# A change to a kernel

A Trainium2 kernel in Tile for eight cores. Each change is traced through the code before it is run; then its result is given, and at the end why.

## The inputs

From the reference program:

~~~python
kernel_name = 'mk_conv_preact_d4_conv_nchw32_r4_824ed0'
~~~

The reference program's inputs, by name, type and shape, before any split over the cores:

~~~text
x: bfloat16 [16, 32, 64, 64]
L0_conv_weights_r: bfloat16 [4, 32, 32, 8, 16]
L0_conv_weights_i: bfloat16 [4, 32, 32, 8, 16]
L1_conv_gain: bfloat16 [1, 6]
L2_conv_weight: bfloat16 [32, 32, 5, 5]
L3_conv_weights: bfloat16 [32, 32, 64, 64]
~~~

## The kernel

This version passes the check below. Parts that the changes do not touch are left out, as marked.

~~~python
import numpy as np
import ml_dtypes
from concourse import mybir
from concourse.libnrt import PhysicalAddress, get_dma_mask_from_physical, logical_to_physical_core_id
BF = mybir.dt.bfloat16
FP = mybir.dt.float32
ALU = mybir.AluOpType
ACT = mybir.ActivationFunctionType
AX = mybir.AxisListType
GROUPS = [list(range(8))]
ALL = ("core_a", "core_b", "hbm")
def input_shard_spec():
    return {
        "x": (ALL, None, None, None),
        "L0_conv_weights_r": (None, None, None, None, ALL),
        "L0_conv_weights_i": (None, None, None, None, ALL),
        "L3_conv_weights": (ALL, None, None, None),
    }
def make_consts():
    C, F = {}, {}
    n = np.arange(64)
    th = 2*np.pi*np.outer(n, n)/64
    cos, sin = np.cos(th), np.sin(th)
    e2 = np.eye(2)
    kxs = list(range(14)) + list(range(50, 64))
    def fwd(halves, extra, order, dc):
        blk = {"r": cos, "-r": -cos, "i": -sin, "-i": sin}
        cols = []
        for a in range(2):
            for k in zip(*halves):
                for kk in k:
                    cols += [blk[order[a][0]][kk], blk[order[a][1]][kk]]
        if extra is not None:
            for a in range(2):
                cols += [blk[order[a][0]][extra], blk[order[a][1]][extra]]
        m = np.array(cols).T
        w = m.shape[1] + (2 if dc else 0)
        out = np.zeros((2, 64, 2, w))
        for p in range(2):
            out[p, :, p, :m.shape[1]] = m
            if dc:
                out[p, :, p, -1] = 0.5
                out[1-p, :, p, -1] = -0.5
        return out.reshape(128, 2*w)
    xo = (("i", "r"), ("-r", "i"))
# ... lines 46 to 60 left out
    def fin(cr, ci):
        K = cr.shape[0]
        out = np.zeros((2, 2, 2, 2, K, 2, 64))
        for gb in range(2):
            for p in range(2):
                out[0, gb, gb, p, :, p] = cr
                out[1, gb, gb, p, :, p] = ci
        return np.concatenate(list(out.reshape(4, 4*K, 128)), 1)
# ... lines 69 to 90 left out
    C["sob"] = np.tile(np.concatenate([sm, df], 1)/32, (2, 1))
# ... lines 92 to 119 left out
    P, NB = 8, 6
# ... lines 121 to 127 left out
    hf = (r >= 0.6).astype(np.float32)
    wk = w[:, fr][:, :, fr]
    hk = hf[fr][:, fr]
    F["mw"] = np.repeat(np.tile(np.transpose(wk, (2, 0, 1)), (8, 1, 1)), 2, 0).reshape(128, 48)
    F["hf"] = np.repeat(np.tile(0.5*hk.T, (8, 1)), 2, 0)
    F["gm"] = (np.arange(128)[:, None] % 32 // 2 == np.arange(16)[None]) * 1.0
    C["ones"] = np.ones((128, 1))
    F["sg"] = np.where(np.arange(128) // 32 % 2 == 0, -1.0, 1.0)[:, None]
    F["bm"] = np.tile(np.eye(2), (64, 1))
    F["avf"] = np.full((128, 128), 1/8192)
    C["b2n"] = -np.sqrt(8)*C["b2"]
    F["sob1"] = np.tile(-C["sob"].sum(0, keepdims=True), (128, 1))
    return C, F
FIRST = ("f0", "avg", "c0", "s0", "c0z", "on0", "fk", "ones")
SECOND = ("k1", "k2", "ident", "e0r", "e0i", "g0")
def kernel(tc, ins, outs):
    nc = tc.nc
    x, out = ins["x"], outs[0]
    C, F = make_consts()
    V, S, T, G = nc.vector, nc.scalar, nc.tensor, nc.gpsimd
    with tc.sbuf_pool(name="sb", bufs=1) as sb, \
# ... lines 149 to 151 left out
        mm, tp = T.matmul, T.transpose
        pid = nc.partition_id()
        def ps():
            return pp.tile([128, 512], FP, name="ps", tag="ps")
        def psb():
            return pp.tile([128, 1024], BF, name="ps", tag="ps")
        def psk():
            return pk.tile([128, 512], FP, name="pk", tag="pk")
        turn = [0]
        def evac(o, i):
            turn[0] += 1
            if turn[0] % 2:
                V.tensor_copy(o, i)
            else:
                S.copy(o, i)
        x0 = sb.tile([128, 16, 2, 64], BF, name="x0")
        xv = x.rearrange("b (g p) h w -> p h g b w", p=2)
        for b in range(2):
            for p in range(2):
                (nc.sync if p else nc.scalar).dma_start(out=x0[64 * p:64 * p + 64, :, b], in_=xv[p][:, :, b])
        K = {}
        def load_consts(names, tag, eng):
            mats = []
            for n in names:
                m = np.zeros((128, C[n].shape[1]), np.float32)
                m[:C[n].shape[0]] = C[n]
                mats.append(m)
            arr = np.concatenate(mats, 1).astype(ml_dtypes.bfloat16)
            d = nc.inline_tensor(arr, name="cst_" + tag)
            t = sb.tile([128, arr.shape[1]], BF, name="cs_" + tag)
            ld = eng.dma_start(out=t[:], in_=d[:, :])
            o = 0
            for n in names:
                K[n] = t[:, o:o + C[n].shape[1]]
                o += C[n].shape[1]
            return ld
        load_consts(FIRST, "a", nc.sync)
        fp = np.concatenate([F["q"], F["mw"], F["hf"], F["gm"], F["sg"], F["bm"], F["avf"], -F["sg"], F["sob1"]], 1).astype(np.float32)
        fd = nc.inline_tensor(fp, name="cst_f")
        ft = sb.tile([128, fp.shape[1]], FP, name="cs_f")
        nc.sync.dma_start(out=ft[:], in_=fd[:, :])
        Q, MW, HF, GM, SG = ft[:, 0:128], ft[:, 128:176], ft[:, 176:184], ft[:, 184:200], ft[:, 200:201]
        SOB1 = ft[:, 332:460]
        BM, AVF, SG2 = ft[:, 201:203], ft[:, 203:331], ft[:, 331:332]
        W0 = sb.tile([128, 2, 2, 32, 16], BF, name="W0")
        for hf in range(2):
            bs = slice(0, 4, 3) if hf == 0 else slice(1, 3)
            wr = ins["L0_conv_weights_r"][bs].rearrange("b i o x y -> i b (o x y)")
            wi = ins["L0_conv_weights_i"][bs].rearrange("b i o x y -> i b (o x y)")
            for row, ver, w in ((0, 0, wi), (0, 1, wr), (1, 0, wr), (1, 1, wi)):
                lo = hf * 64 + row * 32
                nc.sync.dma_start(out=W0[lo:lo + 32, :, ver].rearrange("i b o z -> i b (o z)"), in_=w)
        Wk = sb.tile([128, 32, 2, 64], BF, name="Wk")
        wv = ins["L3_conv_weights"].rearrange("(a b) c h w -> a h b c w", a=2)
# ... lines 206 to 210 left out
        V2 = sb.tile([128, 32, 8, 5], BF, name="V2")
        G.memset(V2[:], 0.0)
        gn = sb.tile([128, 6], BF, name="gn")
        nc.sync.dma_start(out=gn[:], in_=ins["L1_conv_gain"][0:1, :].to_broadcast([128, 6]))
        def late_loads(after):
            loads = [load_consts(tuple(n for n in C if n not in FIRST + SECOND), "c", nc.sync)]
            cw = ins["L2_conv_weight"].rearrange("o c u v -> c o (u v)")
            for hr in range(4):
                loads.append(nc.sync.dma_start(
                    out=V2[32 * hr:32 * hr + 32, :, hr:hr + 5, :].rearrange("c o u v -> c o (u v)"), in_=cw))
            for i in loads:
                tc.add_manual_dep(i.ins, after.ins.name,
                                  mybir.DependencyInfo(mybir.DependencyClass.Sync, mybir.DependencyReason.DATA),
                                  reason="leave the DMA queues to the exchange before it")
        wu = sb.tile([128, 512], BF, name="wu")
        V.memset(wu[:], 0.0)
        wq = sb.tile([128, 1], FP, name="wq")
        S.activation(wq[:], wu[:, 0:1], ACT.Sqrt)
        def busy(n):
            p = psk()
            for _ in range(n):
                mm(p[:], lhsT=wu[:, 0:128], rhs=wu[:], start=True, stop=True)
        W0c = sb.tile([128, 14, 2, 2, 32], BF, name="W0c")
        KB = sb.tile([128, 16, 8, 2, 2, 8, 4], BF, name="KB", tag="big")
        KN = sb.tile([128, 8, 2, 2, 8, 4], BF, name="KN")
# ... lines 236 to 239 left out
        def relay0():
            for bd, lo, n in ((0, 0, 6), (1, 6, 8)):
                o = W0c[:, lo:lo + n].rearrange("p k y v o -> p v o k y")
                i = W0[:, bd, :, :, 0:2 * n].rearrange("p v o (k y) -> p v o k y", y=2)
                V.tensor_scalar(o[:, 0], i[:, 0], SG, None, ALU.mult)
                last = V.tensor_copy(o[:, 1], i[:, 1])
            return last
        Ks = sb.tile([128, 8, 17, 8, 4], BF, name="Ks")
        G.memset(Ks[64:128, :, 16].rearrange("p s w o -> p s (w o)"), 0.0)
        X3 = sb.tile([128, 8, 2, 17, 8], BF, name="X3")
        G.memset(X3[64:128, :, :, 16], 0.0)
        kturn = [0]
        def kevac(o, i, eng):
            kturn[0] += 1
            if eng == "V" or (eng is None and kturn[0] % 2):
                V.tensor_copy(o, i)
            else:
                S.copy(o, i)
        YK = sb.tile([128, 2, 132, 32], BF, name="YK", tag="k17")
        def kgen():
# ... lines 260 to 279 left out
        next(kit)
        def ksteps(n, eng=None):
            for _ in range(n):
                kit.send(eng)
        def a2a(dst, src):
            with tc.collective(replica_groups=GROUPS, shared_outs=[dst[:]], sems=1) as cc:
                (recv,) = cc.sems
                cc.remote_dma_broadcast_einops(dst[:], src[:], remote_sem=recv, rearrange="R p S f -> S p R f")
                cc.wait_inc(recv, 16, acquire=[dst[:]])
        def rstd(name, mean, e2, n, eps=1e-5):
            v = sb.tile([128, n], FP, name=name + "_v")
            V.tensor_tensor(v[:], mean, mean, ALU.mult)
            V.scalar_tensor_tensor(v[:], e2, eps, v[:], ALU.add, ALU.subtract)
            r = sb.tile([128, n], FP, name=name + "_r")
            S.activation(r[:], v[:], ACT.Sqrt)
            V.reciprocal(r[:], r[:])
            return r
        bw = lambda t: t.rearrange("p g (b w) -> p g b w", b=2)
        out_r = {}
        def rstd_c(name, ms):
            t = sb.tile([128, 4, 16], FP, name=name + "_t")
            V.tensor_tensor(t[:].rearrange("p (k b) g -> p k b g", k=2), ms[:].rearrange("p (k g b) -> p k b g", g=16, b=2),
                            GM.unsqueeze(1).unsqueeze(1).to_broadcast([128, 2, 2, 16]), ALU.mult)
            yield
            s = sb.tile([128, 4], FP, name=name + "_sel")
            V.tensor_reduce(s[:], t[:], AX.X, ALU.add)
            yield
            out_r[name] = rstd(name, s[:, 0:2], s[:, 2:4], 2)
        def stats_w(name, xt, sq):
            p = ps()
            for k, t in enumerate((xt, sq)):
                for hb in range(16):
                    mm(p[:, 2 * k:2 * k + 2], lhsT=t[:, 4 * hb:4 * hb + 4].rearrange("p h c -> p (h c)"),
                             rhs=K["on2"], start=hb == 0, stop=hb == 15)
            s = sb.tile([128, 4], FP, name=name + "_s")
            V.tensor_copy(s[:], p[:, 0:4])
            p2 = ps()
            mm(p2[:, 0:4], lhsT=Q, rhs=s[:], start=True, stop=True)
            ms = sb.tile([128, 4], FP, name=name + "_ms")
            V.tensor_copy(ms[:], p2[:, 0:4])
            return ms
        def stats1(p, xt, sq, gs):
            for k, t in enumerate((xt, sq)):
                for g in gs:
                    mm(p[:, 16 * k + g:16 * k + g + 1], lhsT=t[:, g], rhs=K["ones"], start=True, stop=True)
        x0f = x0[:].rearrange("p g b w -> p g (b w)")
        busy(7)
        sq0 = sb.tile([128, 16, 128], BF, name="sq0", tag="sq")
        Y0 = sb.tile([128, 114, 32], BF, name="Y0", tag="Y")
        pst = ps()
        def fwd(Y, xt, f, w, gs, eng):
            for g in gs:
                p = ps()
                mm(p[:, 0:2 * w], lhsT=xt[:, g], rhs=f, start=True, stop=True)
                o, i = Y[:, :, 2 * g:2 * g + 2].rearrange("p k c -> p c k"), p[:, 0:2 * w].rearrange("p (c k) -> p c k", c=2)
                if eng[g] == "V":
                    V.tensor_copy(o, i)
                else:
                    S.copy(o, i)
        def stat_mm(k, t, n):
            tv = bw(t)
            for a in range(n, n + 2):
                mm(pst[:, k * 256:(k + 1) * 256].rearrange("p (g b w) -> p g b w", g=16, b=2), lhsT=K["avg"],
                   rhs=tv[:, :, :, 8 * a:8 * a + 8], start=a == 0, stop=a == 7)
        e0 = "SSSVSVSVSVSVSVSS"
        for h in (0, 8):
            V.tensor_tensor(sq0[:, h:h + 8], x0f[:, h:h + 8], x0f[:, h:h + 8], ALU.mult)
        for g in range(10):
            fwd(Y0, x0f, K["f0"], 114, (g,), e0)
            if g < 8:
                stat_mm(g // 4, sq0[:] if g > 3 else x0f, g % 4 * 2)
        ms0 = sb.tile([128, 64], FP, name="ms0")
        V.tensor_reduce(ms0[:], pst[:].rearrange("p (k w) -> p k w", w=8), AX.X, ALU.add)
        c0 = rstd_c("n0", ms0)
        for g in range(10, 16):
            fwd(Y0, x0f, K["f0"], 114, (g,), e0)
            if g in (11, 13):
                next(c0)
        for _ in c0:
            pass
        r0 = out_r["n0"]
        X0 = sb.tile([128, 8, 2, 14, 2], BF, name="X0")
        p = ps()
        pv = p[:, 0:448].rearrange("p (k b y) -> p k b y", b=2, y=16)
        def lhs(Y, col, n):
            return Y[:, col:col + n].rearrange("p k c -> p (k c)")
        for kp in range(14):
# ... lines 367 to 373 left out
            else:
                mm(o, lhsT=lhs(Y0, 4 * kp, 4), rhs=K["c0"], start=True, stop=False)
                mm(o, lhsT=lhs(Y0, 56 + 4 * kp, 4), rhs=K["s0"], start=False, stop=True)
        for b in range(2):
            V.tensor_scalar(X0[:, :, b].rearrange("p s k y -> p k s y"),
                            pv[:, :, b].rearrange("p k (s y) -> p k s y", y=2), r0[:, b:b + 1], None, ALU.mult)
        X0r = sb.tile([128, 8, 56], BF, name="X0r")
        a2a(X0r, X0[:].rearrange("p s b k y -> p s (b k y)"))
        ksteps(2)
        late_loads(relay0())
        ksteps(9)
        xr = X0r[:].rearrange("p r (b k y) -> p (r b) k y", k=14, y=2)
        p = ps()
        pv0 = p[:, 0:448].rearrange("p (k y r) -> p k y r", k=14, y=2)
        w0v = W0c[:].rearrange("p k y v o -> p k y (v o)")
        for kp in range(14):
            for y in range(2):
                for hf in range(2):
                    lo = 64 * hf
                    mm(pv0[lo:lo + 64, kp, y],
                             lhsT=w0v[lo:lo + 64, kp, y],
                             rhs=xr[lo:lo + 64, :, kp, y], start=True, stop=True)
        P0 = sb.tile([128, 8, 2, 2, 14], BF, name="P0")
        for y in range(2):
            evac(P0[:, :, y].rearrange("p s b k -> p k s b"), pv0[:, :, y].rearrange("p k (s b) -> p k s b", b=2))
        D0 = sb.tile([128, 8, 56], BF, name="D0")
# ... lines 400 to 402 left out
        T0 = sb.tile([32, 2, 32, 2, 14], BF, name="T0")
        t0w = T0[:].rearrange("p r o a k -> p a (r o) k")
        for n, (k0, k1) in enumerate(((0, 4), (4, 8), (8, 11), (11, 14))):
            p = psb()
            for kp in range(k0, k1):
                tp(p[0:32, (kp - k0) * 128:(kp - k0 + 1) * 128], d0v[:, :, kp], K["ident"])
            pv = p[0:32, 0:128 * (k1 - k0)].rearrange("p (k a m) -> p a m k", a=2, m=64)
            for a in range(2):
                (S.copy if n % 2 else V.tensor_copy)(t0w[:, a, :, k0:k1], pv[:, a])
        busy(3)
        Vs = sb.tile([112, 8, 2, 128], BF, name="Vs")
        t0f = T0[:].rearrange("p r o a k -> p r (o a k)")
        for q0 in range(0, 8, 2):
            p = ps()
            for j in range(2):
                for r, e in ((0, "e0r"), (1, "e0i")):
                    mm(p[0:112, j * 256:(j + 1) * 256], lhsT=t0f[:, r, 112 * (q0 + j):112 * (q0 + j) + 112], rhs=K[e][0:32],
                             start=r == 0, stop=r == 1)
            evac(Vs[:, q0:q0 + 2].rearrange("p q r w -> p (q r w)"), p[0:112])
        x1 = sb.tile([128, 16, 128], BF, name="x1")
        x0q = x0[:].rearrange("p (q a) b w -> p a q w b", a=2)
        x1q = x1[:].rearrange("p (q a) (w b) -> p a q w b", a=2, b=2)
        pst = ps()
        sq1 = sb.tile([128, 16, 128], BF, name="sq1", tag="sq")
        for gb in range(2):
            for qh in range(2):
                p = ps()
                for r in range(2):
                    mm(p[:], lhsT=K["g0"][0:112, (2 * r + gb) * 128:(2 * r + gb + 1) * 128],
                             rhs=Vs[:, 4 * qh:4 * qh + 4, r], start=r == 0, stop=r == 1)
                V.tensor_tensor(x1q[:, gb, 4 * qh:4 * qh + 4], p[:].rearrange("p (q w b) -> p q w b", b=2, w=64),
                                x0q[:, gb, 4 * qh:4 * qh + 4], ALU.add)
                gs = slice(8 * qh + gb, 8 * qh + gb + 7, 2)
                S.activation(sq1[:, gs], x1[:, gs], ACT.Square)
                if (gb, qh) != (0, 0):
                    stats1(pst, x1, sq1, last)
                ksteps(1, "S")
                last = range(8 * qh + gb, 8 * qh + gb + 7, 2)
        busy(1)
        stats1(pst, x1, sq1, last)
        mt = sb.tile([128, 6, 8], FP, name="mt")
        V.tensor_tensor(mt[:], MW.rearrange("p (n k) -> p n k", k=8), gn[:].unsqueeze(2).to_broadcast([128, 6, 8]), ALU.mult)
        m0 = sb.tile([128, 8], FP, name="m0")
        V.tensor_reduce(m0[:], mt[:].rearrange("p n k -> p k n"), AX.X, ALU.add)
        V.tensor_scalar(m0[:], m0[:], 0.0, None, ALU.max)
        m1 = sb.tile([128, 8], FP, name="m1")
        V.tensor_tensor(m1[:], m0[:], HF, ALU.mult)
        sm1 = sb.tile([128, 2, 16, 2], FP, name="sm1")
        V.tensor_tensor(sm1[:], pst[:, 0:32].rearrange("p (k g) -> p k g", k=2).unsqueeze(3).to_broadcast([128, 2, 16, 2]),
                        BM.unsqueeze(1).unsqueeze(1).to_broadcast([128, 2, 16, 2]), ALU.mult)
        p = ps()
        mm(p[:, 0:64], lhsT=AVF, rhs=sm1[:].rearrange("p k g b -> p (k g b)"), start=True, stop=True)
        ksteps(3, "S")
        busy(4)
        ms1 = sb.tile([128, 64], FP, name="ms1")
        V.tensor_copy(ms1[:], p[:, 0:64])
        r1 = rstd("n1", ms1[:, 0:32], ms1[:, 32:64], 32)
        x1n = sb.tile([128, 16, 128], BF, name="x1n")
        wbv = lambda t, g, n: t[:, g:g + n].rearrange("p g (w b) -> p g w b", b=2)
        gb4 = lambda t, g, n: t[:, 2 * g:2 * g + 2 * n].rearrange("p (g b) -> p g b", b=2).unsqueeze(2).to_broadcast([128, n, 64, 2])
        def norm_v(g, n):
            V.tensor_tensor(wbv(x1n, g, n), wbv(x1, g, n), gb4(r1[:], g, n), ALU.mult)
        def norm_s(g):
            for b in range(2):
                k = 2 * g + b
                S.activation(x1n[:, g, b::2], x1[:, g, b::2], ACT.Copy, scale=r1[:, k:k + 1])
# ... lines 469 to 476 left out
        mrb = sb.tile([128, 16, 2], FP, name="mrb")
        V.tensor_tensor(mrb[:], ms1[:, 0:32].rearrange("p (g b) -> p g b", b=2), r1[:].rearrange("p (g b) -> p g b", b=2), ALU.mult)
        V.tensor_tensor(mrb[:], mrb[:], BM.unsqueeze(1).to_broadcast([128, 16, 2]), ALU.mult)
        mrs = sb.tile([128, 1], FP, name="mrs")
# ... lines 481 to 483 left out
        xm = sb.tile([128, 128], BF, name="xm")
        V.scalar_tensor_tensor(xm[:], SOB1, mrs[:], pe[:, 0:128], ALU.mult, ALU.add)
        mrg = sb.tile([128, 16], FP, name="mrg")
        V.tensor_reduce(mrg[:], mrb[:], AX.X, ALU.add)
        mrh = sb.tile([128, 2, 16], BF, name="mrh")
# ... lines 489 to 493 left out
        p1 = []
        for g0 in range(0, 16, 4):
# ... lines 496 to 499 left out
        A1 = sb.tile([128, 32, 64], BF, name="A1", tag="t1")
        def a1(k):
            S.copy(A1[:, 8 * k:8 * k + 8].rearrange("p c h -> p (c h)"), p1[k][:])
        ed = sb.tile([128, 128], FP, name="ed")
        S.activation(ed[:], p[:, 0:128], ACT.Square)
        a1(0)
        e2 = sb.tile([128, 64], FP, name="e2")
# ... lines 507 to 511 left out
        Sr = sb.tile([128, 8], FP, name="Sr")
        V.tensor_reduce(Sr[:], e2[:].rearrange("p (t a) -> p t a", a=8), AX.X, ALU.add)
        Srb = sb.tile([128, 8], BF, name="Srb")
        V.tensor_copy(Srb[:], Sr[:])
        Sx = sb.tile([128, 8, 8], BF, name="Sx")
# ... lines 517 to 522 left out
        A2 = sb.tile([128, 32, 64], BF, name="A2", tag="t2")
# ... lines 524 to 530 left out
        A2r = sb.tile([128, 16, 64], BF, name="A2r")
        for k in range(2):
            S.copy(A2r[:, 8 * k:8 * k + 8].rearrange("p c h -> p (c h)"), p2[2 + k][:])
        ksteps(2, "S")
        busy(4)
        mx = sb.tile([128, 4], FP, name="mx")
# ... lines 537 to 540 left out
        ee = sb.tile([128, 8], FP, name="ee")
        V.tensor_scalar(ee[:], p[:, 64:72], mx[:, 1:2], mx[:, 3:4], ALU.subtract, ALU.mult)
        Gm = sb.tile([128, 8, 8], FP, name="Gm")
# ... lines 544 to 546 left out
        Gb = sb.tile([128, 64], BF, name="Gb")
# ... lines 548 to 550 left out
        for k in range(2):
            V.tensor_tensor(A2[:, 8 * k:8 * k + 8], p2[k][:].rearrange("p (c h) -> p c h", h=64), gmf, ALU.mult)
        A3 = sb.tile([128, 16, 128], BF, name="A3", tag="t3")
        for g0 in (8, 12, 0, 4):
            p = ps()
            for j in range(4):
                g = g0 + j
                mm(p[:, 128 * j:128 * j + 128], lhsT=A2[:, 2 * g:2 * g + 2].rearrange("p c h -> p (c h)"), rhs=K["b3"], start=True, stop=True)
            S.copy(A3[:, g0:g0 + 4].rearrange("p g m -> p (g m)"), p[:])
        sq2 = sb.tile([128, 64, 32], BF, name="sq2", tag="sq")
        x2 = sb.tile([128, 68, 32], BF, name="x2")
        for g0 in (8, 12, 0, 4):
            p = ps()
            for j in range(4):
                g = g0 + j
                mm(p[:, 128 * j:128 * j + 128], lhsT=A3[:, g], rhs=K["b4"], start=True, stop=False)
                mm(p[:, 128 * j:128 * j + 128], lhsT=x1[:, g], rhs=K["idp"], start=False, stop=True)
            (V.tensor_copy if g0 % 8 else S.copy)(x2[:, 1:65, 2 * g0:2 * g0 + 8].rearrange("p h (g c) -> p g h c", c=2),
                                                  p[:].rearrange("p (g h c) -> p g h c", g=4, c=2))
            xs = x2[:, 1:65, 2 * g0:2 * g0 + 8]
            V.tensor_tensor(sq2[:, :, 2 * g0:2 * g0 + 8], xs, xs, ALU.mult)
        for d, s_ in ((0, 2), (65, 63), (66, 62), (67, 3)):
            G.tensor_copy(x2[:, d], x2[:, s_])
        ksteps(5, "S")
        ms2 = stats_w("n2", x2[:, 1:65], sq2[:])
        busy(2)
        r2 = rstd("n2", ms2[:, 0:2], ms2[:, 2:4], 2)
        nb2 = sb.tile([128, 2], FP, name="nb2")
        V.scalar_tensor_tensor(nb2[:], ms2[:, 0:2], -1.0, r2[:], ALU.mult, ALU.mult)
        X4 = sb.tile([128, 17, 68, 2], BF, name="X4")
        for i0 in range(0, 17, 3):
            n = min(3, 17 - i0)
            p = ps()
            for j in range(n):
                mm(p[:, 136 * j:136 * j + 136], lhsT=x2[:, 4 * (i0 + j):4 * (i0 + j) + 4].rearrange("p h c -> p (h c)"),
                         rhs=K["pad"], start=True, stop=True)
            pv = p[:, 0:136 * n].rearrange("p (i w b) -> p i w b", b=2, w=68)
            V.tensor_scalar(X4[:, i0:i0 + n, :, 0], pv[:, :, :, 0], r2[:, 0:1], nb2[:, 0:1], ALU.mult, ALU.add)
            S.activation(X4[:, i0:i0 + n, :, 1], pv[:, :, :, 1], ACT.Identity, bias=nb2[:, 1:2], scale=r2[:, 1:2])
        busy(2)
        sq3 = sb.tile([128, 32, 64], BF, name="sq3", tag="sq")
        Kr = sb.tile([128, 8, 17, 8, 4], BF, name="Kr")
        Kx = sb.tile([128, 8, 17, 8, 4], BF, name="Kx")
        def k_exchange():
            a2a(Kr[:].rearrange("p r k w m -> p r (k w m)"), Ks[:].rearrange("p s k w a -> p s (k w a)"))
            for lo in range(0, 128, 64):
                for i in range(2):
                    nc.sync.dma_start(out=Kx[lo + 32 * i:lo + 32 * i + 32].rearrange("p r k w m -> p (r k w m)"),
                                      in_=Kr[lo + 32 - 32 * i:lo + 64 - 32 * i].rearrange("p r k w m -> p (r k w m)"))
        def krelay(v, k, n):
            src = Kx if v else Kr
            for hf in range(2):
                ph = slice(64 * hf, 64 * hf + 64)
                if k == 16:
                    if hf:
                        continue
                    o, i = KN[ph, :, hf, v].rearrange("p w r m -> p r w m"), src[ph, :, 16]
                else:
                    o = KB[ph, k:k + n, :, hf, v].rearrange("p k w r m -> p r (k w) m")
                    i = src[ph, :, k:k + n].rearrange("p r k w m -> p r (k w) m")
                if v:
                    V.tensor_scalar(o, i, SG2[ph], None, ALU.mult)
                else:
                    G.tensor_copy(o, i)
        x3 = sb.tile([128, 32, 64], BF, name="x3")
        for h0 in range(0, 16, 4):
            p = ps()
            pv = p[:].rearrange("p (o h r) -> p o h r", h=4, r=4)
            for j in range(4):
                n = 0
                for dib in range(2):
                    for v in range(5):
                        mm(pv[:, :, j], lhsT=X4[:, h0 + j + dib, 4 - v:68 - v].rearrange("p w b -> p (w b)"),
                                 rhs=V2[:, :, 4 - 4 * dib:8 - 4 * dib, v], start=n == 0, stop=n == 9)
                        n += 1
            if h0 < 8:
                ksteps(8 if h0 else 7)
            if h0 == 4:
                k_exchange()
            o = x3[:, :, 4 * h0:4 * h0 + 16]
            V.tensor_tensor(o, p[:].rearrange("p (o h) -> p o h", h=16),
                            x2[:, 1 + 4 * h0:17 + 4 * h0].rearrange("p h c -> p c h"), ALU.add)
            V.tensor_tensor(sq3[:, :, 4 * h0:4 * h0 + 16], o, o, ALU.mult)
            if h0 == 4:
                krelay(0, 16, 1)
                krelay(0, 0, 8)
                krelay(0, 8, 8)
        x3h = sb.tile([128, 16, 128], BF, name="x3h")
# ... lines 639 to 644 left out
        pst = ps()
        sm3 = sb.tile([128, 64], FP, name="sm3")
        ms3 = sb.tile([128, 64], FP, name="ms3")
        Y3 = sb.tile([128, 134, 32], BF, name="Y3", tag="Y")
# ... lines 649 to 656 left out
        p3 = ps()
# ... lines 658 to 662 left out
        for g in range(10, 16):
            if g in (10, 12):
                next(c3)
            fwd(Y3, x3h, K["f3"], 134, (g,), e3)
        for _ in c3:
            pass
        r3 = out_r["n3"]
        for k0 in range(0, 17, 4):
            n = min(4, 17 - k0)
            p = ps()
            for j in range(n):
                kp = k0 + j
                o = p[:, 128 * j:128 * j + 128]
                if kp == 0:
                    mm(o[0:64], lhsT=lhs(Y3, 0, 2), rhs=K["c3z"], start=True, stop=False)
                    mm(o[0:64], lhsT=lhs(Y3, 132, 2), rhs=K["on3"], start=False, stop=False)
                    mm(o[0:64], lhsT=lhs(Y3, 64, 2), rhs=K["s3"], start=False, stop=True)
                    mm(o[64:128], lhsT=lhs(Y3, 2, 2), rhs=K["c3"], start=True, stop=False)
                    mm(o[64:128], lhsT=lhs(Y3, 66, 2), rhs=K["s3"], start=False, stop=True)
                elif kp == 16:
                    mm(o[0:64], lhsT=lhs(Y3, 128, 2), rhs=K["s3"], start=True, stop=False)
                    mm(o[0:64], lhsT=lhs(Y3, 130, 2), rhs=K["c3n"], start=False, stop=True)
                else:
                    mm(o, lhsT=lhs(Y3, 4 * kp, 4), rhs=K["c3"], start=True, stop=False)
                    mm(o, lhsT=lhs(Y3, 64 + 4 * kp, 4), rhs=K["s3"], start=False, stop=True)
            m = 64 if k0 == 16 else 128
            pv = p[0:m, 0:128 * n].rearrange("p (j b s k) -> p b s j k", b=2, s=8, k=8)
            V.tensor_scalar(X3[0:m, :, 0, k0:k0 + n], pv[:, 0], r3[0:m, 0:1], None, ALU.mult)
            S.activation(X3[0:m, :, 1, k0:k0 + n], pv[:, 1], ACT.Copy, scale=r3[0:m, 1:2])
        X3r = sb.tile([128, 8, 272], BF, name="X3r")
        a2a(X3r, X3[:].rearrange("p s b k w -> p s (b k w)"))
        krelay(1, 16, 1)
        for k in range(0, 16, 8):
            krelay(1, k, 8)
        busy(8)
        xr3 = X3r[:].rearrange("p r (b k w) -> p (r b) k w", k=17, w=8)
        kr3 = KB[:].rearrange("p k w a v r m -> p k w (a v r m)")
        P3 = sb.tile([128, 8, 8, 2, 16], BF, name="P3", tag="t2")
        for k0 in range(0, 16, 4):
            p = ps()
            pv = p[:].rearrange("p (k w r) -> p k w r", k=4, w=8)
            for j in range(4):
                kp = k0 + j
                for w in range(8):
                    mm(pv[:, j, w], lhsT=kr3[:, kp, w], rhs=xr3[:, :, kp, w], start=True, stop=kp > 0)
                    if kp == 0:
                        mm(pv[:, j, w], lhsT=KN[:, w].rearrange("p a v r m -> p (a v r m)"), rhs=xr3[:, :, 16, w], start=False, stop=True)
            for j in range(4):
                evac(P3[:, :, :, :, k0 + j].rearrange("p s w b -> p w s b"), pv[:, j].rearrange("p w (s b) -> p w s b", b=2))
        D3 = sb.tile([128, 8, 256], BF, name="D3", tag="t3")
        a2a(D3, P3[:].rearrange("p s w b k -> p s (w b k)"))
        busy(4)
        xr = sb.tile([128, 4, 4, 128], BF, name="xr", tag="t1")
        for q in range(4):
            p = psb()
            for hl in range(4):
                tp(p[:, 128 * hl:128 * hl + 128], x3[:, 8 * q:8 * q + 8, hl::4].rearrange("p c h -> p (c h)"), K["ident"])
            evac(xr[:, q].rearrange("p l m -> p (l m)"), p[:, 0:512])
        busy(3)
        d3v = D3[:].rearrange("p r (z k) -> p (r z) k", k=16)
        T3 = sb.tile([128, 2, 32, 2, 16], BF, name="T3")
        for k0 in range(0, 16, 4):
            p = psb()
            for j in range(4):
                tp(p[:, 128 * j:128 * j + 128], d3v[:, :, k0 + j], K["ident"])
            pv = p[:, 0:512].rearrange("p (k a r o) -> p r a o k", a=2, o=32, r=2)
            for r in range(2):
                (S.copy if k0 % 8 else V.tensor_copy)(T3[:, r, :, :, k0:k0 + 4].rearrange("p o a k -> p a o k"), pv[:, r])
        busy(1)
        U3 = sb.tile([128, 8, 2, 128], BF, name="U3")
        t3f = T3[:].rearrange("p r o a k -> p r (o a k)")
        of = sb.tile([128, 4, 2, 4, 64], BF, name="of")
        pf = [None] * 4
        def inverse(n):
            q, j = divmod(n, 2)
            if j == 0:
                pf[q] = ps()
            p = psk()
            for r, e in ((0, "e3r"), (1, "e3i")):
                mm(p[:, 0:256], lhsT=t3f[:, r, 128 * n:128 * n + 128], rhs=K[e], start=r == 0, stop=r == 1)
            S.copy(U3[:, n].rearrange("p r w -> p (r w)"), p[:, 0:256])
        def final(n, js):
            q = n // 2
            for hl in range(4):
                for r in range(2):
                    for j in js:
                        mm(pf[q][64 * j:64 * j + 64, 128 * hl:128 * hl + 128],
                           lhsT=K["g3"][:, (4 * r + hl) * 64:(4 * r + hl) * 64 + 64],
                           rhs=U3[:, 2 * q + j, r], start=r == 0, stop=r == 1)
        def finish(q, lo, hi):
            V.tensor_tensor(of[lo:hi, q].rearrange("p b l w -> p l w b"),
                            pf[q][lo:hi].rearrange("p (l w b) -> p l w b", l=4, b=2),
                            xr[lo:hi, q].rearrange("p l (w b) -> p l w b", b=2), ALU.add)
# ... lines 756 to 767 left out
        every = sb.tile([128, 4, 7, 512], BF, name="every", tag="big")
        ov = out.rearrange("b (q c) (h l) w -> q (c h) b (l w)", q=4, l=4)
        chunks = [(0, 0, 64), (0, 64, 128), (1, 0, 128), (2, 0, 128), (3, 0, 128)]
        with tc.collective(replica_groups=GROUPS, shared_outs=[every[:]], sems=5) as cc:
            for n, (q, lo, hi) in enumerate(chunks):
                for arm in tc.SwitchCoreId([mybir.EngineType.Pool], n=512):
# ... lines 774 to 776 left out
                    if rank:
                        pa = PhysicalAddress.from_phys(at[0], node_id=arm.node_id_4)
                        cc.remote_dma(every[lo:hi, q, rank - 1], of[lo:hi, q].rearrange("p b l w -> p (b l w)"),
                                      remote_sem=cc.sems[n], pid=pa.pnc, routing_id=pa.rid,
                                      dma_engine_mask=get_dma_mask_from_physical(arm.pa.phys, at[0]))
                    else:
                        cc.wait_entry_barrier(synchronizes=[every[lo:hi, q]])
                        cc.wait_inc(cc.sems[n], sum(bin(get_dma_mask_from_physical(a, at[0])).count("1") for a in at[1:]),
                                    acquire=[every[lo:hi, q]])
                with tc.If(pid == 0):
                    nc.sync.dma_start(out=ov[q][lo:hi, 0:2], in_=of[lo:hi, q].rearrange("p b l w -> p b (l w)"))
                    nc.sync.dma_start(out=ov[q][lo:hi, 2:16], in_=every[lo:hi, q].rearrange("p r (b f) -> p (r b) f", b=2))
~~~

## The check

Each version is built for the chip and then run in the instruction-level simulator with its race detector on. The run must end, and the outputs must be finite and agree with the reference within bounds. A version can fail by a data race, a semaphore race, a deadlock, NaN or inf, wrong values, a read of memory that it has not written, or a refusal by the build. The simulator fills memory that was never written with NaN and refuses most reads of bytes that still belong to an earlier tile. Tile gives a tile its slot at its first write; tiles of one tag take their slots in the order in which the code first writes them, while other ready work may be reordered; a deadlock over slots is found when the kernel is built.

## Change 1, to the kernel above

~~~diff
--- before.py
+++ after.py
@@ -137,6 +137,7 @@
     F["avf"] = np.full((128, 128), 1/8192)
     C["b2n"] = -np.sqrt(8)*C["b2"]
     F["sob1"] = np.tile(-C["sob"].sum(0, keepdims=True), (128, 1))
+    F["bmb"] = np.kron(np.eye(2), np.ones((64, 1)))
     return C, F
 FIRST = ("f0", "avg", "c0", "s0", "c0z", "on0", "fk", "ones")
 SECOND = ("k1", "k2", "ident", "e0r", "e0i", "g0")
@@ -168,7 +169,7 @@
         xv = x.rearrange("b (g p) h w -> p h g b w", p=2)
         for b in range(2):
             for p in range(2):
-                (nc.sync if p else nc.scalar).dma_start(out=x0[64 * p:64 * p + 64, :, b], in_=xv[p][:, :, b])
+                nc.sync.dma_start(out=x0[64 * p:64 * p + 64, :, b], in_=xv[p][:, :, b])
         K = {}
         def load_consts(names, tag, eng):
             mats = []
@@ -185,13 +186,14 @@
                 K[n] = t[:, o:o + C[n].shape[1]]
                 o += C[n].shape[1]
             return ld
-        load_consts(FIRST, "a", nc.sync)
-        fp = np.concatenate([F["q"], F["mw"], F["hf"], F["gm"], F["sg"], F["bm"], F["avf"], -F["sg"], F["sob1"]], 1).astype(np.float32)
+        load_consts(FIRST, "a", nc.scalar)
+        fp = np.concatenate([F["q"], F["mw"], F["hf"], F["gm"], F["sg"], F["bm"], F["avf"], -F["sg"], F["sob1"], F["bmb"]], 1).astype(np.float32)
         fd = nc.inline_tensor(fp, name="cst_f")
         ft = sb.tile([128, fp.shape[1]], FP, name="cs_f")
         nc.sync.dma_start(out=ft[:], in_=fd[:, :])
         Q, MW, HF, GM, SG = ft[:, 0:128], ft[:, 128:176], ft[:, 176:184], ft[:, 184:200], ft[:, 200:201]
         SOB1 = ft[:, 332:460]
+        BMB = ft[:, 460:462]
         BM, AVF, SG2 = ft[:, 201:203], ft[:, 203:331], ft[:, 331:332]
         W0 = sb.tile([128, 2, 2, 32, 16], BF, name="W0")
         for hf in range(2):
@@ -246,8 +248,8 @@
             return last
         Ks = sb.tile([128, 8, 17, 8, 4], BF, name="Ks")
         G.memset(Ks[64:128, :, 16].rearrange("p s w o -> p s (w o)"), 0.0)
-        X3 = sb.tile([128, 8, 2, 17, 8], BF, name="X3")
-        G.memset(X3[64:128, :, :, 16], 0.0)
+        X3 = [sb.tile([128, 8, 2, 9 - i, 8], BF, name=f"X3{i}") for i in range(2)]
+        G.memset(X3[0][64:128, :, :, 8], 0.0)
         kturn = [0]
         def kevac(o, i, eng):
             kturn[0] += 1
@@ -286,6 +288,12 @@
                 (recv,) = cc.sems
                 cc.remote_dma_broadcast_einops(dst[:], src[:], remote_sem=recv, rearrange="R p S f -> S p R f")
                 cc.wait_inc(recv, 16, acquire=[dst[:]])
+        def a2a2(dst, src):
+            with tc.collective(replica_groups=GROUPS, shared_outs=[d[:] for d in dst], sems=2) as cc:
+                for i in range(2):
+                    cc.remote_dma_broadcast_einops(dst[i][:], src[i], remote_sem=cc.sems[i], rearrange="R p S f -> S p R f")
+                for i in range(2):
+                    cc.wait_inc(cc.sems[i], 16, acquire=[dst[i][:]])
         def rstd(name, mean, e2, n, eps=1e-5):
             v = sb.tile([128, n], FP, name=name + "_v")
             V.tensor_tensor(v[:], mean, mean, ALU.mult)
@@ -314,6 +322,7 @@
             s = sb.tile([128, 4], FP, name=name + "_s")
             V.tensor_copy(s[:], p[:, 0:4])
             p2 = ps()
+            ksteps(3, "S")
             mm(p2[:, 0:4], lhsT=Q, rhs=s[:], start=True, stop=True)
             ms = sb.tile([128, 4], FP, name=name + "_ms")
             V.tensor_copy(ms[:], p2[:, 0:4])
@@ -322,6 +331,11 @@
             for k, t in enumerate((xt, sq)):
                 for g in gs:
                     mm(p[:, 16 * k + g:16 * k + g + 1], lhsT=t[:, g], rhs=K["ones"], start=True, stop=True)
+        def sums(p, mask, name):
+            t = sb.tile([128, 2, 16, 2], FP, name=name)
+            V.tensor_tensor(t[:], p[:, 0:32].rearrange("p (k g) -> p k g", k=2).unsqueeze(3).to_broadcast([128, 2, 16, 2]),
+                            mask.unsqueeze(1).unsqueeze(1).to_broadcast([128, 2, 16, 2]), ALU.mult)
+            return t
         x0f = x0[:].rearrange("p g b w -> p g (b w)")
         busy(7)
         sq0 = sb.tile([128, 16, 128], BF, name="sq0", tag="sq")
@@ -336,24 +350,25 @@
                     V.tensor_copy(o, i)
                 else:
                     S.copy(o, i)
-        def stat_mm(k, t, n):
-            tv = bw(t)
-            for a in range(n, n + 2):
-                mm(pst[:, k * 256:(k + 1) * 256].rearrange("p (g b w) -> p g b w", g=16, b=2), lhsT=K["avg"],
-                   rhs=tv[:, :, :, 8 * a:8 * a + 8], start=a == 0, stop=a == 7)
-        e0 = "SSSVSVSVSVSVSVSS"
+        e0 = "SSSSVSVSVSVSVSVS"
         for h in (0, 8):
             V.tensor_tensor(sq0[:, h:h + 8], x0f[:, h:h + 8], x0f[:, h:h + 8], ALU.mult)
-        for g in range(10):
+        fwd(Y0, x0f, K["f0"], 114, range(0, 4), e0)
+        stats1(pst, x0f, sq0, range(0, 8))
+        fwd(Y0, x0f, K["f0"], 114, range(4, 6), e0)
+        stats1(pst, x0f, sq0, range(8, 16))
+        fwd(Y0, x0f, K["f0"], 114, range(6, 8), e0)
+        sm0 = sums(pst, BMB, "sm0")
+        fwd(Y0, x0f, K["f0"], 114, range(8, 10), e0)
+        p0 = ps()
+        mm(p0[:, 0:64], lhsT=AVF, rhs=sm0[:].rearrange("p k g b -> p (k g b)"), start=True, stop=True)
+        ms0 = sb.tile([128, 64], FP, name="ms0")
+        fwd(Y0, x0f, K["f0"], 114, range(10, 11), e0)
+        V.tensor_copy(ms0[:], p0[:, 0:64])
+        c0 = rstd_c("n0", ms0)
+        for g in range(11, 16):
             fwd(Y0, x0f, K["f0"], 114, (g,), e0)
-            if g < 8:
-                stat_mm(g // 4, sq0[:] if g > 3 else x0f, g % 4 * 2)
-        ms0 = sb.tile([128, 64], FP, name="ms0")
-        V.tensor_reduce(ms0[:], pst[:].rearrange("p (k w) -> p k w", w=8), AX.X, ALU.add)
-        c0 = rstd_c("n0", ms0)
-        for g in range(10, 16):
-            fwd(Y0, x0f, K["f0"], 114, (g,), e0)
-            if g in (11, 13):
+            if g in (12, 14):
                 next(c0)
         for _ in c0:
             pass
@@ -381,7 +396,8 @@
         a2a(X0r, X0[:].rearrange("p s b k y -> p s (b k y)"))
         ksteps(2)
         late_loads(relay0())
-        ksteps(9)
+        ksteps(5, "S")
+        ksteps(5)
         xr = X0r[:].rearrange("p r (b k y) -> p (r b) k y", k=14, y=2)
         p = ps()
         pv0 = p[:, 0:448].rearrange("p (k y r) -> p k y r", k=14, y=2)
@@ -409,7 +425,7 @@
             pv = p[0:32, 0:128 * (k1 - k0)].rearrange("p (k a m) -> p a m k", a=2, m=64)
             for a in range(2):
                 (S.copy if n % 2 else V.tensor_copy)(t0w[:, a, :, k0:k1], pv[:, a])
-        busy(3)
+        ksteps(2)
         Vs = sb.tile([112, 8, 2, 128], BF, name="Vs")
         t0f = T0[:].rearrange("p r o a k -> p r (o a k)")
         for q0 in range(0, 8, 2):
@@ -424,22 +440,25 @@
         x1q = x1[:].rearrange("p (q a) (w b) -> p a q w b", a=2, b=2)
         pst = ps()
         sq1 = sb.tile([128, 16, 128], BF, name="sq1", tag="sq")
+        p1 = []
         for gb in range(2):
             for qh in range(2):
                 p = ps()
                 for r in range(2):
                     mm(p[:], lhsT=K["g0"][0:112, (2 * r + gb) * 128:(2 * r + gb + 1) * 128],
                              rhs=Vs[:, 4 * qh:4 * qh + 4, r], start=r == 0, stop=r == 1)
-                V.tensor_tensor(x1q[:, gb, 4 * qh:4 * qh + 4], p[:].rearrange("p (q w b) -> p q w b", b=2, w=64),
-                                x0q[:, gb, 4 * qh:4 * qh + 4], ALU.add)
-                gs = slice(8 * qh + gb, 8 * qh + gb + 7, 2)
-                S.activation(sq1[:, gs], x1[:, gs], ACT.Square)
-                if (gb, qh) != (0, 0):
-                    stats1(pst, x1, sq1, last)
-                ksteps(1, "S")
-                last = range(8 * qh + gb, 8 * qh + gb + 7, 2)
+                p1.append(p)
         busy(1)
-        stats1(pst, x1, sq1, last)
+        for n, p in enumerate(p1):
+            gb, qh = divmod(n, 2)
+            V.tensor_tensor(x1q[:, gb, 4 * qh:4 * qh + 4], p[:].rearrange("p (q w b) -> p q w b", b=2, w=64),
+                            x0q[:, gb, 4 * qh:4 * qh + 4], ALU.add)
+            gs = slice(8 * qh + gb, 8 * qh + gb + 7, 2)
+            S.activation(sq1[:, gs], x1[:, gs], ACT.Square)
+            stats1(pst, x1, sq1, range(8 * qh + gb, 8 * qh + gb + 7, 2))
+            if n < 3:
+                busy(1)
+        ksteps(3, "S")
         mt = sb.tile([128, 6, 8], FP, name="mt")
         V.tensor_tensor(mt[:], MW.rearrange("p (n k) -> p n k", k=8), gn[:].unsqueeze(2).to_broadcast([128, 6, 8]), ALU.mult)
         m0 = sb.tile([128, 8], FP, name="m0")
@@ -447,13 +466,10 @@
         V.tensor_scalar(m0[:], m0[:], 0.0, None, ALU.max)
         m1 = sb.tile([128, 8], FP, name="m1")
         V.tensor_tensor(m1[:], m0[:], HF, ALU.mult)
-        sm1 = sb.tile([128, 2, 16, 2], FP, name="sm1")
-        V.tensor_tensor(sm1[:], pst[:, 0:32].rearrange("p (k g) -> p k g", k=2).unsqueeze(3).to_broadcast([128, 2, 16, 2]),
-                        BM.unsqueeze(1).unsqueeze(1).to_broadcast([128, 2, 16, 2]), ALU.mult)
+        sm1 = sums(pst, BM, "sm1")
         p = ps()
         mm(p[:, 0:64], lhsT=AVF, rhs=sm1[:].rearrange("p k g b -> p (k g b)"), start=True, stop=True)
-        ksteps(3, "S")
-        busy(4)
+        busy(5)
         ms1 = sb.tile([128, 64], FP, name="ms1")
         V.tensor_copy(ms1[:], p[:, 0:64])
         r1 = rstd("n1", ms1[:, 0:32], ms1[:, 32:64], 32)
@@ -556,7 +572,7 @@
             for j in range(4):
                 g = g0 + j
                 mm(p[:, 128 * j:128 * j + 128], lhsT=A2[:, 2 * g:2 * g + 2].rearrange("p c h -> p (c h)"), rhs=K["b3"], start=True, stop=True)
-            S.copy(A3[:, g0:g0 + 4].rearrange("p g m -> p (g m)"), p[:])
+            (V.tensor_copy if g0 == 4 else S.copy)(A3[:, g0:g0 + 4].rearrange("p g m -> p (g m)"), p[:])
         sq2 = sb.tile([128, 64, 32], BF, name="sq2", tag="sq")
         x2 = sb.tile([128, 68, 32], BF, name="x2")
         for g0 in (8, 12, 0, 4):
@@ -565,20 +581,23 @@
                 g = g0 + j
                 mm(p[:, 128 * j:128 * j + 128], lhsT=A3[:, g], rhs=K["b4"], start=True, stop=False)
                 mm(p[:, 128 * j:128 * j + 128], lhsT=x1[:, g], rhs=K["idp"], start=False, stop=True)
-            (V.tensor_copy if g0 % 8 else S.copy)(x2[:, 1:65, 2 * g0:2 * g0 + 8].rearrange("p h (g c) -> p g h c", c=2),
-                                                  p[:].rearrange("p (g h c) -> p g h c", g=4, c=2))
-            xs = x2[:, 1:65, 2 * g0:2 * g0 + 8]
-            V.tensor_tensor(sq2[:, :, 2 * g0:2 * g0 + 8], xs, xs, ALU.mult)
+            v = g0 in (12, 4)
+            (V.tensor_copy if v else S.copy)(x2[:, 1:65, 2 * g0:2 * g0 + 8].rearrange("p h (g c) -> p g h c", c=2),
+                                             p[:].rearrange("p (g h c) -> p g h c", g=4, c=2))
+            xs, sq = x2[:, 1:65, 2 * g0:2 * g0 + 8], sq2[:, :, 2 * g0:2 * g0 + 8]
+            if v or g0 == 8:
+                V.tensor_tensor(sq, xs, xs, ALU.mult)
+            else:
+                S.activation(sq, xs, ACT.Square)
         for d, s_ in ((0, 2), (65, 63), (66, 62), (67, 3)):
             G.tensor_copy(x2[:, d], x2[:, s_])
         ksteps(5, "S")
         ms2 = stats_w("n2", x2[:, 1:65], sq2[:])
-        busy(2)
         r2 = rstd("n2", ms2[:, 0:2], ms2[:, 2:4], 2)
         nb2 = sb.tile([128, 2], FP, name="nb2")
         V.scalar_tensor_tensor(nb2[:], ms2[:, 0:2], -1.0, r2[:], ALU.mult, ALU.mult)
         X4 = sb.tile([128, 17, 68, 2], BF, name="X4")
-        for i0 in range(0, 17, 3):
+        def pad_x(i0):
             n = min(3, 17 - i0)
             p = ps()
             for j in range(n):
@@ -587,7 +606,8 @@
             pv = p[:, 0:136 * n].rearrange("p (i w b) -> p i w b", b=2, w=68)
             V.tensor_scalar(X4[:, i0:i0 + n, :, 0], pv[:, :, :, 0], r2[:, 0:1], nb2[:, 0:1], ALU.mult, ALU.add)
             S.activation(X4[:, i0:i0 + n, :, 1], pv[:, :, :, 1], ACT.Identity, bias=nb2[:, 1:2], scale=r2[:, 1:2])
-        busy(2)
+        for i0 in range(0, 12, 3):
+            pad_x(i0)
         sq3 = sb.tile([128, 32, 64], BF, name="sq3", tag="sq")
         Kr = sb.tile([128, 8, 17, 8, 4], BF, name="Kr")
         Kx = sb.tile([128, 8, 17, 8, 4], BF, name="Kx")
@@ -623,9 +643,11 @@
                         mm(pv[:, :, j], lhsT=X4[:, h0 + j + dib, 4 - v:68 - v].rearrange("p w b -> p (w b)"),
                                  rhs=V2[:, :, 4 - 4 * dib:8 - 4 * dib, v], start=n == 0, stop=n == 9)
                         n += 1
-            if h0 < 8:
-                ksteps(8 if h0 else 7)
-            if h0 == 4:
+            if h0 == 0:
+                pad_x(12)
+                pad_x(15)
+                ksteps(11)
+            if h0 == 0:
                 k_exchange()
             o = x3[:, :, 4 * h0:4 * h0 + 16]
             V.tensor_tensor(o, p[:].rearrange("p (o h) -> p o h", h=16),
@@ -667,7 +689,7 @@
         for _ in c3:
             pass
         r3 = out_r["n3"]
-        for k0 in range(0, 17, 4):
+        for k0 in (0, 4, 16, 8, 12):
             n = min(4, 17 - k0)
             p = ps()
             for j in range(n):
@@ -687,30 +709,33 @@
                     mm(o, lhsT=lhs(Y3, 64 + 4 * kp, 4), rhs=K["s3"], start=False, stop=True)
             m = 64 if k0 == 16 else 128
             pv = p[0:m, 0:128 * n].rearrange("p (j b s k) -> p b s j k", b=2, s=8, k=8)
-            V.tensor_scalar(X3[0:m, :, 0, k0:k0 + n], pv[:, 0], r3[0:m, 0:1], None, ALU.mult)
-            S.activation(X3[0:m, :, 1, k0:k0 + n], pv[:, 1], ACT.Copy, scale=r3[0:m, 1:2])
-        X3r = sb.tile([128, 8, 272], BF, name="X3r")
-        a2a(X3r, X3[:].rearrange("p s b k w -> p s (b k w)"))
+            xo, kk = X3[k0 in (8, 12)], 8 if k0 == 16 else k0 % 8
+            V.tensor_scalar(xo[0:m, :, 0, kk:kk + n], pv[:, 0], r3[0:m, 0:1], None, ALU.mult)
+            S.activation(xo[0:m, :, 1, kk:kk + n], pv[:, 1], ACT.Copy, scale=r3[0:m, 1:2])
+        X3r = [sb.tile([128, 8, 144 - 16 * i], BF, name=f"X3r{i}") for i in range(2)]
+        a2a2(X3r, [t[:].rearrange("p s b k w -> p s (b k w)") for t in X3])
         krelay(1, 16, 1)
         for k in range(0, 16, 8):
             krelay(1, k, 8)
         busy(8)
-        xr3 = X3r[:].rearrange("p r (b k w) -> p (r b) k w", k=17, w=8)
+        xr3 = [X3r[i][:].rearrange("p r (b k w) -> p (r b) k w", k=9 - i, w=8) for i in range(2)]
         kr3 = KB[:].rearrange("p k w a v r m -> p k w (a v r m)")
-        P3 = sb.tile([128, 8, 8, 2, 16], BF, name="P3", tag="t2")
+        P3 = [sb.tile([128, 8, 8, 2, 8], BF, name=f"P3{i}", tag=f"p3{i}") for i in range(2)]
         for k0 in range(0, 16, 4):
             p = ps()
             pv = p[:].rearrange("p (k w r) -> p k w r", k=4, w=8)
+            i = k0 // 8
             for j in range(4):
                 kp = k0 + j
                 for w in range(8):
-                    mm(pv[:, j, w], lhsT=kr3[:, kp, w], rhs=xr3[:, :, kp, w], start=True, stop=kp > 0)
+                    mm(pv[:, j, w], lhsT=kr3[:, kp, w], rhs=xr3[i][:, :, kp - 8 * i, w], start=True, stop=kp > 0)
                     if kp == 0:
-                        mm(pv[:, j, w], lhsT=KN[:, w].rearrange("p a v r m -> p (a v r m)"), rhs=xr3[:, :, 16, w], start=False, stop=True)
+                        mm(pv[:, j, w], lhsT=KN[:, w].rearrange("p a v r m -> p (a v r m)"), rhs=xr3[0][:, :, 8, w],
+                           start=False, stop=True)
             for j in range(4):
-                evac(P3[:, :, :, :, k0 + j].rearrange("p s w b -> p w s b"), pv[:, j].rearrange("p w (s b) -> p w s b", b=2))
-        D3 = sb.tile([128, 8, 256], BF, name="D3", tag="t3")
-        a2a(D3, P3[:].rearrange("p s w b k -> p s (w b k)"))
+                evac(P3[i][:, :, :, :, k0 % 8 + j].rearrange("p s w b -> p w s b"), pv[:, j].rearrange("p w (s b) -> p w s b", b=2))
+        D3 = [sb.tile([128, 8, 128], BF, name=f"D3{i}") for i in range(2)]
+        a2a2(D3, [t[:].rearrange("p s w b k -> p s (w b k)") for t in P3])
         busy(4)
         xr = sb.tile([128, 4, 4, 128], BF, name="xr", tag="t1")
         for q in range(4):
@@ -719,12 +744,12 @@
                 tp(p[:, 128 * hl:128 * hl + 128], x3[:, 8 * q:8 * q + 8, hl::4].rearrange("p c h -> p (c h)"), K["ident"])
             evac(xr[:, q].rearrange("p l m -> p (l m)"), p[:, 0:512])
         busy(3)
-        d3v = D3[:].rearrange("p r (z k) -> p (r z) k", k=16)
+        d3v = [D3[i][:].rearrange("p r (z k) -> p (r z) k", k=8) for i in range(2)]
         T3 = sb.tile([128, 2, 32, 2, 16], BF, name="T3")
         for k0 in range(0, 16, 4):
             p = psb()
             for j in range(4):
-                tp(p[:, 128 * j:128 * j + 128], d3v[:, :, k0 + j], K["ident"])
+                tp(p[:, 128 * j:128 * j + 128], d3v[k0 // 8][:, :, k0 % 8 + j], K["ident"])
             pv = p[:, 0:512].rearrange("p (k a r o) -> p r a o k", a=2, o=32, r=2)
             for r in range(2):
                 (S.copy if k0 % 8 else V.tensor_copy)(T3[:, r, :, :, k0:k0 + 4].rearrange("p o a k -> p a o k"), pv[:, r])
@@ -784,5 +809,9 @@
                         cc.wait_inc(cc.sems[n], sum(bin(get_dma_mask_from_physical(a, at[0])).count("1") for a in at[1:]),
                                     acquire=[every[lo:hi, q]])
                 with tc.If(pid == 0):
-                    nc.sync.dma_start(out=ov[q][lo:hi, 0:2], in_=of[lo:hi, q].rearrange("p b l w -> p b (l w)"))
+                    if n < 2:
+                        nc.sync.dma_start(out=ov[q][lo:hi, 0:2], in_=of[lo:hi, q].rearrange("p b l w -> p b (l w)"))
                     nc.sync.dma_start(out=ov[q][lo:hi, 2:16], in_=every[lo:hi, q].rearrange("p r (b f) -> p (r b) f", b=2))
+                    if n == 1:
+                        for k in range(1, 4):
+                            nc.sync.dma_start(out=ov[k][:, 0:2], in_=of[:, k].rearrange("p b l w -> p b (l w)"))
~~~

### Trace

1. Hunks in diff order.
 - `F["bmb"]`: a [128, 2] mask, placed last in `fp`; `BMB = ft[:, 460:462]`.
 - The `x0` loads all move to `nc.sync`; `load_consts(FIRST, ...)` moves to `nc.scalar`.
 - `X3`: one tile becomes two, `[128,8,2,9,8]` and `[128,8,2,8,8]`; the memset index goes from 16 to 8.
 - `a2a2` is new: two broadcasts, two semaphores.
 - `ksteps(3, "S")` is added inside `stats_w`; `sums` is added.
 - `n0` statistics: `stat_mm` is removed; `stats1`, `sums` and an `AVF` matmul are used; `e0` is altered.
 - `ksteps` counts are regrouped in several places; `p1` holds four PSUM tiles in the x1 stage.
 - `A3` and `sq2` engine choices change.
 - `pad_x` is a function; rows 12 to 16 are made after the first convolution block; `k_exchange` moves to `h0 == 0`.
 - The X3 loop order is `(0, 4, 16, 8, 12)`; `X3r`, `P3` and `D3` become pairs; tags `t2` and `t3` are dropped for P3 and D3.
 - The output stores of `of[:, 1..3]` move to the trip `n == 1`.

2. Column offsets of `fp`: q 128, mw 48 (176), hf 8 (184), gm 16 (200), sg 1 (201), bm 2 (203), avf 128 (331), -sg 1 (332), sob1 to 460 by `ft[:, 332:460]`, bmb 460:462. `np.kron(np.eye(2), np.ones((64, 1)))` is [128, 2], so the concatenation is legal.

3. Does the new n0 statistic equal a mean over the right elements? `x0[64p+h, g, b, w]` gives `x0f[:, g]` as [128 (p h), 128 (b w)]. `stats1` uses it as lhsT against a [128, 1] column of ones, so the output partition is 64b + w, summed over p and h. BMB keeps partitions 0 to 63 for b = 0 and 64 to 127 for b = 1. AVF is 1/8192 everywhere, and 2·64·64 = 8192. The result is (k g b), the order in which `rstd_c` reads `ms`. This closes.

4. Are all 32 columns of `pst` written before `sums`? `range(0, 8)` then `range(8, 16)` for k = 0 and 1 write columns 0..15 and 16..31. Each is one matmul with start and stop. The Trainium skill says the first matmul of a group clears bits over the bank, not data, so finished columns survive. `sq0` is written for h = 0 and 8 before that. `ones` is in FIRST. Inside Tile the changed DMA issuers keep their dependencies through the tiles.

5. `stat_mm` is gone. Does anything still call it? No printed line does. Lines 649 to 656 and 658 to 662 (n3) are left out; the tiles `sm3` and `p3` there point to a sum followed by a second matmul. Not guessed further.

6. x1 stage: the first writes are p1[0], p1[1], p1[2], p1[3], then `pst`. Could slots lock? The size of `pp` is left out. Each p1 reader is `V.tensor_tensor(x1q..., p[:]..., x0q...)`, which needs only that tile and x0; if `pst` had to take p1[0]'s slot, the add comes first and frees it. No cycle. `stats1` reads x1 and sq1 at g = 8qh+gb+{0,2,4,6}, exactly the columns just written. All four trips cover 16 groups.

7. `pad_x`: trips 0, 3, 6, 9 make rows 0..11. Convolution h0 = 0 reads rows h0+j+dib = 0..4, h0 = 4 reads 4..8, h0 = 8 reads 8..12, h0 = 12 reads 12..16. Rows 12..16 are produced in the h0 = 0 trip. `n`, `p` and `pv` are local to `pad_x`, so the convolution's `p` is intact for the later add.

8. `ksteps` total, printed lines only. Before: 2 + 9 + 4·1 + 3 + 2 + 5 + 8 + 7 = 40. After: 2 + 5 + 5 + 2 + 3 + 2 + 5 + 3 (`stats_w`, called once in print) + 11 = 38. Does that leave part of `Ks` unwritten when `k_exchange` sends it? The number of steps with work is in lines 260 to 279, left out, and further `ksteps` calls may stand in left-out lines, equal in both versions. If the old total was exact, two last steps are missing, and Ks holds NaN where they would have written. If `kgen` yields after its work is done and at least two of the old total's steps were such yields, nothing is missing. The old `8 if h0 else 7` looks fitted to a count. The printed lines do not decide this. It stays open as the main risk.

9. `k_exchange` at h0 = 0 precedes the `krelay(0, ...)` calls at h0 = 4; Kr and Kx have their own tiles. The relay reads come after the receive wait through Tile's dependency on `acquire=[dst[:]]`.

10. X3 halves: k0 = 0, 4 → tile 0, kk 0, 4; k0 = 16 → tile 0, kk 8, n = 1, 64 partitions, the other 64 memset by `X3[0][64:128, :, :, 8]`; k0 = 8, 12 → tile 1, kk 0, 4. Every byte is written. Free sizes: 2·9·8 = 144 and 2·8·8 = 128, matching `144 - 16 * i`. The reader: kp = 0 uses `xr3[0]` index 0, kp = 7 index 7, kp = 8 `xr3[1]` index 0, kp = 15 index 7; KN uses `xr3[0]` index 8, which is k = 16.

11. `a2a2` semaphores: can one wait be met by the other broadcast? `cc.sems[0]` and `cc.sems[1]` are distinct, each waited to 16 with its own acquired tile, as in `a2a`. The Trainium skill warns about two in-flight DMAs sharing one semaphore; here they do not. Sources are access patterns already, so `src[i]` is one tile.

12. P3 pair: `k0 % 8 + j` runs 0..7 in each; free size 8·2·8 = 128 matches D3. `d3v[k0 // 8][:, :, k0 % 8 + j]` reads the same k. New SBUF: P3 and D3 leave shared tags, 4096 + 4096 bytes, plus 256 for sm0 and 8 in ft. X3 and X3r totals are unchanged at 4352 each. Printed large tiles (KB 32768, YK 16896, Ks, Kr and Kx 26112, Y 8576, Wk 8192, and many of about 4096) come to roughly 195 KB with the growth, against about 212,800; constant widths are left out, so the total cannot be formed. It looks to fit.

13. Engines: `S.activation(sq, xs, ACT.Square)` reads and writes SBUF; `A3` by V for g0 = 4 reads PSUM. Both are legal. For g0 = 8, S copies and V squares; for 0, S does both; for 12 and 4, V does both. All slices of sq2 are covered.

14. Final stores: q = 0 halves go at n = 0 and 1, q = 1..3 at n = 1. `of[:, k]` is produced by `finish`, whose calls fall in left-out lines before the collective. Waiting for `of` on core 0 waits on no remote core beyond exchanges already done, so no cycle appears. All of `ov[..., 0:2]` is stored once.

15. Weighing: layouts, slots, semaphores and first writes close on printed lines. The riskiest new access is the earlier send of `Ks` with 38 printed steps in place of 40. No printed line proves a shortage, and a surplus of steps in the old total would make it harmless; a shortage would show as unwritten Ks bytes. For the rest, the index pairs of step 10 close the riskiest rewrite. The forecast leans to a pass, with the step count as the reservation.

Verdict before the run: it passes the check (chance of passing: 64 in 100).

### Result

The version read memory that it had not written, or went out of bounds.

~~~text
concourse.bass_interp.WorkerFailure: Worker process crashed during simulation: 1 (exit code 1), 4 (exit code 1)
Worker 1 raised RuntimeError: Attempt to read data for sbuf tensor Ks_156 (id: 19) accessed memory that's partially uninitialized
(The other workers' errors are in this exception's `raised`, and on stderr.)
~~~

## Trying a fix

Step 8 found this fault: worker 1's partially uninitialized `Ks_156` fits the 38 printed steps before `k_exchange`, against 40 before the change. The repair must supply two more before the send; `ksteps(11)` is the last place, and `ksteps(13)` restores 40 without altering earlier groups.

~~~diff
--- before.py
+++ after.py
@@ -647,5 +647,5 @@
                 pad_x(12)
                 pad_x(15)
-                ksteps(11)
+                ksteps(13)
             if h0 == 0:
                 k_exchange()
~~~

With 13 the printed calls advance `kgen` 40 times before the exchange, the total that the passing kernel made, so every write to `Ks` precedes its send. Unprinted calls are the same in both versions. No SBUF tile is added. The remaining risk is a fault in the split exchanges or the regrouped stores that the early stop hid; the traced indices and semaphores make that unlikely. Chance of passing: 87 in 100.

The patched version passed the check.

The pass confirms that two more steps before the send leave no byte of `Ks` unwritten when it is read, and that the rest of the change holds in the check; the patched version was not run on a chip. The body of `kgen` is left out, so which bytes the last two steps write cannot be read here; that they complete `Ks` is inferred from the step totals and from the two runs, which differ only in this count. It cures the fault and keeps the earlier exchange at `h0 == 0`, which now has two more steps ahead of it. An earlier group, such as the `ksteps(2)` after the `T0` copies, could probably take them too.

## Why change 1 failed

The check refuses most reads of memory that the kernel has not written, this exchange's read of `Ks` among them, and an exchange that sends a whole tile reads every byte of it. Before the change the split `8 if h0 else 7` issued the last 15 steps ahead of the send. On a chip (not run) the code's own data flow settles it: leftover bytes would be broadcast into `Kr` as kernel coefficients and used by the `KB` and `KN` matmuls, so the harm is real.

The trace in hindsight. Step 8 had the right sums and named the right consequence, then left them as "It stays open as the main risk"; step 15 turned that into a forecast of a pass. Its claim that "first writes close on printed lines" was false, since the only printed write of `Ks` is the memset of `Ks[64:128, :, 16]`, and the rest must come from the left-out body of `kgen`. The assumption carried along was that surplus yields in `kgen` might absorb the missing steps.

The printed code argued against this. `ksteps(8 if h0 else 7)` is an odd split that looks fitted to a total. The change moved steps between several calls as if to keep a budget. After `k_exchange()` no printed line advances the generator, while the send takes all of `Ks[:]`. A deficit of two against the only total known to pass should have outweighed an unseen surplus.

Step 9 is right about the destinations `Kr` and `Kx` and the order of the relay reads, but it did not ask whether `Ks`, the source, was complete at the earlier send. Step 12's "roughly 195 KB" rests partly on tiles that it did not list; the growth it gives, 4096 + 4096 + 256 + 8 bytes, is right, and the build accepted the kernel.

To carry over. When a change redistributes steps of a generator whose output is sent whole at one point, add up the steps issued before that send in both versions, and treat a lower total than the passing one as a likely unwritten read unless the code shows a surplus.
